# Moving one chunk of every sixteenth edge group from the indirect gather to single-row copies issued by the sync engine, in both message-passing layers

A Trainium2 kernel in Tile, reviewed for correctness before it was run.

## The reference

~~~python
import numpy as np
import jax
import jax.numpy as jnp
def _softmax(x, axis=-1):
    return jax.nn.softmax(x, axis=axis)
def _gelu(x):
    return jax.nn.gelu(x, approximate=True)
def _silu(x):
    return jax.nn.silu(x)
def _sigmoid(x):
    return jax.nn.sigmoid(x)
def _layernorm(x, axis=-1, eps=1e-05):
    m = jnp.mean(x, axis=axis, keepdims=True)
    v = jnp.var(x, axis=axis, keepdims=True)
    return (x - m) / jnp.sqrt(v + eps)
def _scatter_add(tgt, idx, src, axis=0):
    return tgt.at[idx].add(src)
def _segment_sum(src, seg, n):
    return jax.ops.segment_sum(src, seg, n)
kernel_name = 'mk_gnn_preln_d1_gnn_r8_e1dc40'
def setup_inputs(seed: int=0):
    np.random.seed(seed)
    _w = jnp.asarray
    def _rec_inputs():
        import jax
        import jax.numpy as jnp
        _gk = jax.random.key(seed)
        x = -0.000202 + 1 * jax.random.normal(jax.random.fold_in(_gk, 1), (12500, 128), jnp.float32)
        src = jax.random.randint(jax.random.fold_in(_gk, 2), (200000,), 0, 12500, jnp.int32)
        dst = jax.random.randint(jax.random.fold_in(_gk, 3), (200000,), 0, 12500, jnp.int32)
        _o = jnp.argsort(dst, stable=True)
        src = src[_o]
        dst = dst[_o]
        edge_attr_128 = -8.16379e-05 + 0.999858 * jax.random.normal(jax.random.fold_in(_gk, 12), (200000, 128), jnp.float32)
        edge_weight = jax.random.uniform(jax.random.fold_in(_gk, 13), (200000,), jnp.float32, 0.0, 0.999998)
        return (x, src, dst, edge_attr_128, edge_weight)
    x, src, dst, edge_attr_128, edge_weight = _rec_inputs()
    def _L0_gnn_setup():
        import jax, jax.numpy as jnp
        import numpy as np
        N_NODES = 6250
        N_EDGES = 100000
        D = 128
        EPS = 1e-12
        key = jax.random.key(seed)
        ks = jax.random.split(key, 12)
        s = 1.0 / np.sqrt(D)
        return {'node_features': jax.random.normal(ks[0], (N_NODES, D), jnp.float32), 'edge_features': jax.random.normal(ks[1], (N_EDGES, D), jnp.float32), 'src': jax.random.randint(ks[2], (N_EDGES,), 0, N_NODES, jnp.int32), 'dst': jax.random.randint(ks[3], (N_EDGES,), 0, N_NODES, jnp.int32), 'edge_weight_raw': jax.random.uniform(ks[4], (N_EDGES,), jnp.float32), 'W_pool': jax.random.normal(ks[5], (D, D), jnp.float32) * s, 'b_pool': jnp.zeros((D,), jnp.float32), 'W1_self': jax.random.normal(ks[6], (D, D), jnp.float32) * s, 'W1_neigh': jax.random.normal(ks[7], (D, D), jnp.float32) * s, 'b1': jnp.zeros((D,), jnp.float32), 'W2_self': jax.random.normal(ks[8], (D, D), jnp.float32) * s, 'W2_neigh': jax.random.normal(ks[9], (D, D), jnp.float32) * s, 'b2': jnp.zeros((D,), jnp.float32)}
    _L0_gnn_all = _L0_gnn_setup()
    _L0_gnn_in = {k: v for k, v in _L0_gnn_all.items() if k in ('W_pool', 'b_pool', 'W1_self', 'W1_neigh', 'b1', 'W2_self', 'W2_neigh', 'b2')}
    del _L0_gnn_all
    return {'x': x, 'src': src, 'dst': dst, 'edge_attr_128': edge_attr_128, 'edge_weight': edge_weight, 'L0_gnn_W_pool': _L0_gnn_in['W_pool'], 'L0_gnn_b_pool': _L0_gnn_in['b_pool'], 'L0_gnn_W1_self': _L0_gnn_in['W1_self'], 'L0_gnn_W1_neigh': _L0_gnn_in['W1_neigh'], 'L0_gnn_b1': _L0_gnn_in['b1'], 'L0_gnn_W2_self': _L0_gnn_in['W2_self'], 'L0_gnn_W2_neigh': _L0_gnn_in['W2_neigh'], 'L0_gnn_b2': _L0_gnn_in['b2']}
def reference(x, src, dst, edge_attr_128, edge_weight, L0_gnn_W_pool, L0_gnn_b_pool, L0_gnn_W1_self, L0_gnn_W1_neigh, L0_gnn_b1, L0_gnn_W2_self, L0_gnn_W2_neigh, L0_gnn_b2):
    import jax
    import jax.numpy as jnp
    def _L0_gnn_ref(node_features, edge_features, src, dst, edge_weight_raw, W_pool, b_pool, W1_self, W1_neigh, b1, W2_self, W2_neigh, b2):
        import jax, jax.numpy as jnp
        import numpy as np
        N_NODES = 6250
        N_EDGES = 100000
        D = 128
        EPS = 1e-12
        N = node_features.shape[0]
        deg = jax.ops.segment_sum(jnp.ones_like(edge_weight_raw), dst, num_segments=N)
        wsum = jax.ops.segment_sum(edge_weight_raw, dst, num_segments=N)
        w = edge_weight_raw / jnp.maximum(wsum, EPS)[dst]
        feat = jax.nn.relu(node_features @ W_pool + b_pool)
        msg = feat[src] * w[:, None]
        neigh = jax.ops.segment_max(msg, dst, num_segments=N)
        neigh = jnp.where(deg[:, None] > 0, neigh, 0.0)
        rst = node_features @ W1_self + neigh @ W1_neigh + b1
        nrm = jnp.linalg.norm(rst, axis=1, keepdims=True)
        rst = rst / jnp.maximum(nrm, EPS)
        h = jax.nn.relu(rst)
        msg2 = h[src] * w[:, None]
        neigh2 = jax.ops.segment_sum(msg2, dst, num_segments=N) / jnp.maximum(deg, 1.0)[:, None]
        out = jax.nn.relu(h @ W2_self + neigh2 @ W2_neigh + b2)
        return out
    h = jnp.maximum(_layernorm(x, axis=-1), 0.0)
    x = x + _L0_gnn_ref(h, edge_attr_128, src, dst, edge_weight, L0_gnn_W_pool, L0_gnn_b_pool, L0_gnn_W1_self, L0_gnn_W1_neigh, L0_gnn_b1, L0_gnn_W2_self, L0_gnn_W2_neigh, L0_gnn_b2)
    return x
_drawn_inputs = setup_inputs
def setup_inputs(seed=0):
    import zlib
    import numpy as np
    out = dict(_drawn_inputs(seed))
    spreads = {'L0_gnn_b_pool': (0.0, 0.8), 'L0_gnn_b1': (0.0, 0.8), 'L0_gnn_b2': (0.0, 0.1)}
    factors = {'edge_weight': 8.0, 'L0_gnn_W_pool': 8.0, 'L0_gnn_W1_neigh': 8.0, 'L0_gnn_W2_neigh': 8.0}
    for name, (base, spread) in spreads.items():
        noise = np.random.default_rng([zlib.crc32(name.encode()), seed]).standard_normal(out[name].shape)
        drawn = base * np.exp(spread * noise) if base else spread * noise
        out[name] = jnp.asarray(drawn.astype(out[name].dtype))
    for name, factor in factors.items():
        out[name] = (out[name] * factor).astype(out[name].dtype)
    return out
~~~

## The kernel before

This version passed the check below.

Parts that the change does not touch are left out, as marked.

~~~python
from contextlib import ExitStack
import concourse.bass as bass
import concourse.tile as tile
from concourse import mybir
from concourse._compat import with_exitstack
F32 = mybir.dt.float32
BF16 = mybir.dt.bfloat16
I16 = mybir.dt.int16
I32 = mybir.dt.int32
U8 = mybir.dt.uint8
AF = mybir.ActivationFunctionType
OP = mybir.AluOpType
AX = mybir.AxisListType
PSUM = bass.MemoryType.PSUM
DRAM = bass.MemoryType.DRAM
P = 128
D = 128
G = 512
Q = 4
LW = 48
LAG = 4
NEG = -3.0e38
LN_EPS = 1e-5
TINY = 1e-12
PAST = 1 << 20
SLOW_B = 64
BL = 8
XC = 8
FIRST = 17
RING = 8
LATE = 4
EARLY = 3
WIDE = 18
LESS = 3 * WIDE
MID = 14
LEAST = LESS + 4 * MID
TABLES_AT = (8320, 58688)
BURST = 16
HIGH = 1.0e30
KEPT = 4
PAIR = 2
PART = 24
PART_AT = (0, 1, 9, 17)
ADDED = PART_AT[-1] + PART
SCRATCH = 8192
MORE = 3
@with_exitstack
def gnn_kernel(ctx, tc, x, src, dst, ew, w_pool, b_pool, w1s, w1n, b1, w2s, w2n, b2, out):
    nc = tc.nc
    N = x.shape[0]
    E = src.shape[0]
    HI = -(-N // P)
    NP = HI * P
    NF = N // P
    GF, TAIL = divmod(E, G)
    NG = GF + 1
    NT = -(-NG // P)
    RHO = N * G / E
    assert GF > LESS and NT == 4 and TAIL > 0 and TAIL % Q == 0 and E % SLOW_B == 0 and D == x.shape[1]
    const = ctx.enter_context(tc.tile_pool(name="const", bufs=1))
    dram = ctx.enter_context(tc.tile_pool(name="dram", bufs=1, space=DRAM))
    feat_d = dram.tile([NP, D], F32, name="feat_d")
    h_d = dram.tile([NP, D], F32, name="h_d")
    keep_d = dram.tile([NT * P, G], BF16, name="keep_d")
    s_d = dram.tile([2, NP], F32, name="s_d")
    at_d = dram.tile([2 * NT * P, G], I32, name="at_d")
    one_way, other_way = (const.tile([P, NP + LW], F32, name=f"way_{i}") for i in range(2))
# ... lines 68 to 70 left out
    srcT = const.tile([P, NT, Q, P], I32)
    ewT = const.tile([P, NT, Q, P], F32)
    w2T = const.tile([P, NT, Q, P], F32)
    locT = const.tile([P, NT, Q, P], BF16)
    lastT = const.tile([P, NT, Q // 2, P], F32)
    invT = const.tile([P, NT, Q // 2, P], F32)
    bases = const.tile([1, NT * P], I32)
    unfit = const.tile([1, 1], I32)
    W = {name: const.tile([P, D], F32, name=f"w_{name}") for name in ("pool", "1s", "1n", "2s", "2n")}
    b1_all, b2_all = (const.tile([P, D], F32, name=f"b_{i}") for i in range(2))
    bp_all = const.tile([P, D], F32)
    near_ones = const.tile([P, 3 * P], F32)
    ident = near_ones[:, P:2 * P]
    cols = const.tile([P, 2, LW], F32)
    both = ExitStack()
    rp = both.enter_context(tc.tile_pool(name="rows", bufs=1))
    gp = both.enter_context(tc.tile_pool(name="eg", bufs=1))
    prep = ExitStack()
    wk = prep.enter_context(tc.tile_pool(name="n0", bufs=2))
    ps = prep.enter_context(tc.tile_pool(name="n0p", bufs=2, space=PSUM))
# ... lines 91 to 100 left out
    full = [gp.tile([P, Q, D], F32, name=f"gt{k}") for k in range(RING + MORE)]
# ... lines 102 to 108 left out
    assert len(ring) == WIDE and len(mid) == MID and FIRST < WIDE
    def buffer(g, wide):
        if not wide:
            return full[g % len(full)]
        if WIDE <= g < WIDE + 3:
            k = g - WIDE
            return (work(f"f{k}").rearrange("p (q d) -> p q d", d=D) if k < 2 else ewT[:, 1])
        h = g if g < WIDE else g - 3
        if h < LESS:
            return ring[h % WIDE]
        return mid[(h - LESS) % MID] if h < LEAST else full[(h - LEAST) % len(full)]
    dr = rp.tile([P, NT, G + 2], I32)
    er = rp.tile([P, NT, G], F32)
# ... lines 122 to 126 left out
    def load_edges(eng, a, tl, lead, t):
        o, k, row = t * P * G, min(P, GF - t * P), 0
        if lead and t == 0:
            eng.dma_start(tl[0:1, 0, 1:], a[None, 0:G + 1])
            row, o, k = 1, G, k - 1
        for n in (k // 16 * 16, k % 16):
            if n > 0:
                eng.dma_start(
                    tl[row:row + n, t, :],
                    bass.AP(tensor=a.tensor, offset=a.offset + o - lead, ap=[[G, n], [1, G + 2 * lead]]))
            o, row = o + n * G, row + n
        if t == NT - 1:
            r = GF % P
# ... lines 140 to 159 left out
    load_x(0, Q)
    load_edges(nc.scalar, src, sr, 0, 0)
    nc.scalar.dma_start(W["pool"], w_pool)
    nc.scalar.dma_start(bp_all, b_pool[None, :].to_broadcast([P, D]))
    load_x(Q, Q)
    load_edges(nc.scalar, dst, dr, 1, 0)
    load_edges(nc.scalar, ew, er, 0, 0)
    for t0 in range(2 * Q, HI, XC):
        load_x(t0, XC)
    bp_col = rp.tile([P, 1], F32)
    nc.sync.dma_start(bp_col, b_pool[:, None])
    b1_col, b2_col = (rp.tile([P, 1], F32, name=f"b{i}_col") for i in (1, 2))
    ones_w = rp.tile([P, P], F32)
    listed = rp.tile([P, P], I32)
    nc.vector.memset(ones_w, 1.0)
    def load_rest():
        for t in range(1, NT):
            load_edges(nc.sync, src, sr, 0, t)
            yield
        for name, w in (("1s", w1s), ("1n", w1n), ("2s", w2s), ("2n", w2n)):
            nc.sync.dma_start(W[name], w)
            yield
        for tl, b in ((b1_all, b1), (b2_all, b2)):
            nc.sync.dma_start(tl, b[None, :].to_broadcast([P, D]))
# ... lines 184 to 190 left out
    diff = wk.tile([P, 3 * P], F32, bufs=1)
    nc.gpsimd.iota(diff, pattern=[[1, 3 * P]], base=-P, channel_multiplier=-1,
                   allow_small_or_imprecise_dtypes=True)
    nc.gpsimd.iota(cols[:, 0, :], pattern=[[1, LW]], base=0, channel_multiplier=0,
                   allow_small_or_imprecise_dtypes=True)
    nc.gpsimd.iota(cols[:, 1, :], pattern=[[1, LW]], base=1, channel_multiplier=0,
                   allow_small_or_imprecise_dtypes=True)
    need = rp.tile([P, NT], F32)
    nc.gpsimd.iota(need, pattern=[[P, NT]], base=-LAG, channel_multiplier=1,
                   allow_small_or_imprecise_dtypes=True)
    nc.gpsimd.memset(agg1[:, NP:], 0.0)
    nc.vector.tensor_scalar(near_ones, diff, 0.0, None, op0=OP.is_equal)
# ... lines 203 to 205 left out
    late_nodes = rp.tile([P, LATE], F32)
    nc.gpsimd.iota(late_nodes, pattern=[[P, LATE]], base=(HI - LATE) * P, channel_multiplier=1,
                   allow_small_or_imprecise_dtypes=True)
    sums = rp.tile([P, NT + 2], F32)
    counts = rp.tile([P, NT + 2], F32)
    heads = rp.tile([P, NT + 2], F32)
    bad = rp.tile([P, NT, 8], F32)
    for tl in (sums, counts, heads):
        nc.vector.memset(tl, 0.0)
    ones_r = rp.tile([P, G], BF16)
    nc.vector.memset(ones_r, 1.0)
    def work(name, n=G, dtype=F32):
        return rp.tile([P, n], dtype, name=f"r_{name}")
    def columns(get, f, n):
        pt = get()
        for j in range(n):
            nc.tensor.transpose(pt[:, j, :], f[:, j * P:(j + 1) * P], ident)
        return pt[:, :n, :]
    def carried(get, a, t, near, wrap, step):
        pe = get()[:, 0, 0:1]
        nc.tensor.matmul(pe, shift[near], a[:, t + 1:t + 2], start=True, stop=False)
        nc.tensor.matmul(pe, shift[wrap], a[:, t + 1 + step:t + 2 + step], start=False, stop=True)
        return pe
    def backwards(a):
        return bass.AP(tensor=a.tensor, offset=a.offset + G - 1, ap=[list(a.ap[0]), [-1, G]])
    def pairs(a):
        return a.rearrange("p (c two) -> p c two", two=2)
# ... lines 233 to 420 left out
    ones_f = rp.tile([P, 1], F32)
    nc.vector.memset(ones_f, 1.0)
    eps = rp.tile([P, 1], F32)
    nc.vector.memset(eps, LN_EPS)
    def pq():
        return ps.tile([P, Q, P], F32, name="pq")
    def sources():
        for t in range(NT):
            f = wk.tile([P, G], F32, name="sf")
# ... lines 430 to 433 left out
            for layer in range(2):
                row = (layer * NT + t) * P
                place = wk.tile([P, G], I32, name="sa")
# ... lines 437 to 440 left out
    def edges_of(g):
        ne = G if g < GF else TAIL
        return *divmod(g, P), ne, [(j, min(P, ne - j * P)) for j in range(-(-ne // P))]
    def gather(gt, table_d, g, only=None, last=None, besides=()):
        t, r, ne, chunks = edges_of(g)
        limit = {} if last is None else dict(bounds_check=last, oob_is_err=False)
# ... lines 447 to 455 left out
    def raw_stats(r):
        mv = rp.tile([P, Q, 2], F32, name="raw_mv", bufs=3)
        for q in range(Q):
            st = rp.tile([P, 6], F32, name="raw_st", bufs=2)
            nc.vector.bn_stats(st, gts[r][:, q, :])
            nc.vector.bn_aggr(mv[:, q, :], st)
        rstd = rp.tile([P, Q], F32, name="raw_rstd", bufs=3)
        nc.scalar.activation(rstd, mv[:, :, 1], AF.Sqrt, bias=eps)
        raws[r] = mv, rstd
    def raw_scale(r):
        mv, rstd = raws[r]
        nc.vector.reciprocal(rstd, rstd)
        off = rp.tile([P, Q], F32, name="raw_off", bufs=3)
# ... lines 469 to 491 left out
    def split_bias():
        hi, mid = (wk.tile([P, D], BF16, name=f"b_{k}", bufs=1) for k in ("hi", "mid"))
        low, acc = (wk.tile([P, D], F32, name=f"b_{k}", bufs=1) for k in ("low", "acc"))
# ... lines 495 to 501 left out
        rows = wk.tile([P, Q, D], BF16, name="b_rows", bufs=1)
        nc.vector.tensor_copy(rows, acc[:, None, :].to_broadcast([P, Q, D]))
        return rows
    ends = rp.tile([P, 4], F32)
    signs, zero_high = ends[:, 0:1], ends[:, 2:4]
    def sign_tiles():
        turn = wk.tile([P, D], F32, name="b_acc", bufs=1)
# ... lines 509 to 526 left out
    def clip(g, on_scalar):
        t0, n = groups[g]
        pf = pfs.pop(g)
        fr = wk.tile([P, Q, D], F32, name="fr", bufs=3)
# ... lines 531 to 535 left out
    for i in range(len(groups) + 3):
        at = [groups[i - k] if 0 <= i - k < len(groups) else None for k in range(3)]
        if at[1]:
# ... lines 539 to 541 left out
            off = wk.tile([P, Q], F32, name="off")
            nc.vector.tensor_tensor(off, offs.pop(i - 1), rstd, OP.mult)
            xn = wk.tile([P, Q, D], F32, name="xn")
            pt = pts[i - 1] = ps.tile([P, Q, P], F32, name="pt")
# ... lines 546 to 553 left out
        if at[0]:
            t0, n = at[0]
            mv = wk.tile([P, Q, 2], F32, name="mv")
            if n < Q:
                nc.vector.memset(mv, 1.0)
            for q in range(n):
                st = wk.tile([P, 6], F32, name="st")
                nc.vector.bn_stats(st, xs[:, t0 + q, :])
                nc.vector.bn_aggr(mv[:, q, :], st)
            rstd = rstds[i] = wk.tile([P, Q], F32, name="rstd")
            nc.scalar.activation(rstd, mv[:, :, 1], AF.Sqrt, bias=eps)
            offs[i] = ps.tile([P, Q], F32, name="neg")
            nc.vector.tensor_scalar(offs[i], mv[:, :, 0], -1.0, None, op0=OP.mult)
        if at[2]:
# ... lines 568 to 570 left out
            pf = pfs[i - 2] = ps.tile([P, Q, D], F32, name="pf")
# ... lines 572 to 594 left out
        if i == len(groups) - 1:
            w_first, kt_first = (rp.tile([P, G], F32, name=f"r_f{k}") for k in range(2))
# ... lines 597 to 626 left out
    class Columns:
        def __init__(self, engine, copy, ahead_of, table, layer, lists, slot, after, lead, j, every, first, end,
                     even=False, within=8):
            self.engine, self.copy, self.ahead_of = engine, copy, ahead_of
            self.table, self.layer, self.at = table.bitcast(U8), layer, TABLES_AT[layer]
            self.lists, self.slot, self.j = lists, slot, j
            self.place, self.held, self.plan = {}, {}, {}
            self.order, self.ready, self.pending = [], set(), None
            while (g := first + int(len(self.place) * every)) < end:
                part = len(self.place) * every % 1 if even else 0
                self.place[g] = len(self.place) % 2
                span = min(every, within)
                begin = g - int(span) - lead
                steps = P // BURST
                assert begin >= 3
                for turn, step in ((begin - 2, self.load), *((g + k, step) for k, step in after)):
                    self.plan.setdefault(turn, []).append((step, g, 0))
                for k in range(steps):
                    turn = begin + int(k * span / steps + part)
                    self.plan.setdefault(turn, []).append((self.fetch, g, k * BURST))
                    self.order.append((g, k * BURST, turn))
        def takes(self, g):
            return g in self.place
        def column(self, at):
            at = at.with_bounds(min_val=self.at, max_val=self.at + 4 * (N - 1), guaranteed_mod_val=0, out_of_modulus=4)
            return self.table[:, bass.ds(at - self.at, 4)].bitcast(F32)
        def load(self, g, _):
            row = self.layer * NT * P + g
            nc.sync.dma_start(self.lists[self.place[g]], at_d[row:row + 1, self.j * P:(self.j + 1) * P])
            self.ready.add(g)
        def places_of(self, g, r):
            _, self.held[g, r] = nc.values_load_multi_w_load_instructions(
                self.lists[self.place[g]][:, r:r + BURST], [self.engine], min_val=self.at,
                max_val=self.at + 4 * (N - 1),
                skip_runtime_bounds_check_because="sources of edges are nodes, as the gathers have it")
        def fetch(self, g, r):
            if (g, r) not in self.held:
                self.places_of(g, r)
            self.copy(self.slot(g), r, [self.column(at) for at in self.held.pop((g, r))])
            now = next(k for k, o in enumerate(self.order) if o[:2] == (g, r))
            for g2, r2, turn in self.order[now + 1:now + 2]:
                if g2 in self.ready:
                    self.pending = g2, r2
                    if self.ahead_of is not None and (not self.ahead_of or turn == self.order[now][2]):
                        self.ahead()
        def ahead(self):
# ... lines 673 to 675 left out
        def fetch_one(self, i):
            left = self.plan.get(i, [])
            for n, (step, g, r) in enumerate(left):
                if step == self.fetch:
                    del left[n]
                    step(g, r)
                    break
        def turn(self, i, *steps):
            for step, g, r in self.plan.get(i, ()):
                if step in steps:
                    step(g, r)
    def lists_of(k):
        return [listed[at:at + 1, :] for at in (64 * k, 64 * k + 32)]
    def by_scalar(out, in_, **scale):
        nc.scalar.activation(out, in_, AF.Copy, **scale)
    def one_by_one(slot, r, columns_read):
        for e, column in enumerate(columns_read, r):
            by_scalar(slot[:, e:e + 1], column)
    def two_by_two(slot, r, columns_read):
        for e in range(0, BURST, 2):
            nc.vector.scalar_tensor_tensor(slot[:, r + e:r + e + 2], zero_high, columns_read[e],
# ... lines 697 to 701 left out
    def wide1(t):
        return Q if t < (HI - LATE) // Q * Q else PAIR if t < HI - LATE else 1
    def wide2(t):
        return Q if t < NF // Q * Q else 1
    def turns(wide, behind, least=0):
        out = {}
        g = i = 0
        for n in range(HI):
            while g < NG - 1 and (g + 1 - LAG) * RHO < (n - n % wide(n) + wide(n)) * P:
                g += 1
            i = max(i + 1, g + behind, least)
# ... lines 713 to 717 left out
    def window_at(engine, g):
        if g % BL == 0 or engine not in held:
            lo = g // BL * BL
            _, held[engine] = nc.values_load_multi_w_load_instructions(
                bases[0:1, lo:min(lo + BL, NG)], [engine], min_val=0, max_val=N - 1,
                skip_runtime_bounds_check_because="destinations of edges are nodes, as the gathers have it")
        return held[engine][g % BL]
    own = {}
    def linear(ps, t, n, nT, self_w, neigh_w, bias=None):
        po = own.pop(t, None)
        if po is None:
            po = ps.tile([P, D], F32, name="pn")
            linear_own(po, t, self_w, n)
        if bias is not None:
            nc.tensor.matmul(po, ident, bias, start=False, stop=False)
        nc.tensor.matmul(po, nT, W[neigh_w], start=False, stop=True)
        return po
    def linear_own(po, t, self_w, n=1):
        nc.tensor.matmul(po, strided(turned_to[self_w], t, n), W[self_w], start=True, stop=False)
    together = {}
    def nodes1(wk, ps, t, nT, store=True):
        n = wide1(t) if store else 1
        po = linear(ps, t, n, nT, "1s", "1n")
        yield
        r = wk.tile([P, D], F32, name="r", bufs=2)
        nc.vector.tensor_tensor(r, po, b1_all, OP.add)
        yield
        sq = wk.tile([P, D], F32, name="sq", bufs=1)
        ss = wk.tile([P, 1], F32)
# ... lines 747 to 753 left out
        else:
            if t % n == 0:
                together["h"] = wk.tile([P, n, D], F32, name=f"h{n}", bufs=2)
# ... lines 757 to 764 left out
        ph = ps.tile([P, P], F32, name="pn")
# ... lines 766 to 776 left out
    def quad1(wk, pn, t):
        po = linear_quad(pn, t, agg1, "1s", "1n")
        yield
        sq = wk.tile([P, G], F32, name="sq4", bufs=1)
        hT = wk.tile([P, G], F32, name="hT4", bufs=1)
# ... lines 782 to 798 left out
        h = wk.tile([P, G], F32, name="sq4", bufs=1).rearrange("p (q d) -> p q d", d=D)
        nc.scalar.activation(h, ph, AF.Copy)
        nc.sync.dma_start(runs(h_d, t, Q, Q), in_runs(h, Q))
    def quad2(wk, pn, t, xr):
        po = linear_quad(pn, t, agg2, "2s", "2n")
        yield
        oT = wk.tile([P, G], F32, name="oT4", bufs=1)
# ... lines 806 to 808 left out
        for q in range(Q):
            nc.tensor.transpose(pt[:, q, :], strided(oT, q, Q), ident)
        yield
        o = wk.tile([P, Q, D], F32, name="o4", bufs=2)
        nc.vector.tensor_tensor(o, pt, xr, OP.add)
        nc.sync.dma_start(runs(out, t, Q, Q), in_runs(o, Q))
    def x_rows(wk, t, n, bufs):
        xr = wk.tile([P, n, D], F32, name=f"xr{n}", bufs=bufs)
        if n > 1:
            nc.sync.dma_start(in_runs(xr, n), runs(x, t, n, n))
        else:
            (q, p, view), = rows_of(x, t, 1)
            nc.sync.dma_start(xr[:p], view)
        return xr
    def nodes2(wk, ps, t, n, nT, xr):
# ... lines 824 to 826 left out
        if t % n == 0:
            together["o"] = wk.tile([P, n, D], F32, name=f"o{n}", bufs=2)
# ... lines 829 to 838 left out
    with tc.manual_schedule(), tc.tile_pool(name="ew", bufs=3) as wk, \
            tc.tile_pool(name="ep", bufs=3, space=PSUM) as ps:
        jobs = [(due, job(lambda: ps.tile([P, Q, P], F32, name="pq", bufs=1), t)) for due, job, t in background()]
        def side_step():
            while jobs:
# ... lines 844 to 846 left out
                elif i < due:
                    break
        pms, scs, sels, prs, rws, pas = ({} for _ in range(6))
        bycol = []
        for k, engine, copy, j, every, first in ((0, mybir.EngineType.DVE, two_by_two, 1, 8, FIRST + 16),
                                                 (1, mybir.EngineType.Activation, one_by_one, 2, 4.25, FIRST + 13)):
            def slot(g, j=j):
                return buffer(g, True)[:, j, :]
            def multiplied(g, _, j=j, slot=slot):
                nc.tensor.matmul(pms[g][:, j * P:(j + 1) * P], W["pool"], slot(g), start=True, stop=True)
            def cut(g, _, k=k, j=j):
                part = pms[g][:, j * P:(j + 1) * P]
                for sign, some in ((1.0, part),) if k else ((-1.0, pairs(part)[:, :, 0]), (1.0, pairs(part)[:, :, 1])):
                    nc.scalar.activation(some, some, AF.Relu, bias=bp_col, scale=sign)
            bycol.append(Columns(engine, copy, k == 0, one_way, 0, lists_of(k), slot,
                                 ((0, multiplied), (0, cut)), 1, j, every, first, NG - 1))
            bycol[-1].multiplied, bycol[-1].cut = multiplied, cut
        two_pr = ps.tile([P, 2, Q // 2, D], F32, bufs=1)
        turn = turns(wide1, 6)
        busy = {}
        def keep_tile():
            return wk.tile([P, KEPT, G], BF16, name="kt", bufs=2)
        def begin_node():
            if i in turn:
                n = turn[i]
                if wide1(n) < Q:
                    st = nodes1(wk, ps, n, strided(agg1, n, wide1(n)))
# ... lines 874 to 880 left out
        def due(k):
            return i - k if 0 <= i - k < NG else None
        def window_copy(g):
            if g is not None:
                at = window_at(mybir.EngineType.Activation, g).with_bounds(
                    min_val=first_of(g), max_val=N - 1, guaranteed_mod_val=0, out_of_modulus=1)
                nc.scalar.activation(agg1[:, bass.ds(at, LW)], pas.pop(g), AF.Copy)
        def node_stage(k):
            if (i, k) in busy:
# ... lines 890 to 895 left out
        def pq():
            return ps.tile([P, Q, P], F32, name="pq", bufs=1)
        def pn():
            return ps.tile([P, Q, P], F32, name="pn")
        keep_rows(2, keep_tile())
        carry = NEG
        for i in range(max(turn) + 6):
            if i == NG - 8:
                h_late = work("f0")
                early = [er[:, e].rearrange("p (q d) -> p q d", d=D) for e in range(EARLY)]
                nc.vector.memset(er[:, :EARLY], 0.0)
            if i >= NG:
                window_copy(due(5))
            node_stage(5)
            node_stage(-7)
            if i % KEPT == 0 and i and i + 2 < NG:
                keep_rows(i + 2, keep_tile())
            if FIRST <= i < NG:
                gts[i] = gather(buffer(i, True), feat_d, i, besides=bycol)
            if i + 1 < NG:
                weight_rows(i + 1, wk.tile([P, G], F32, name="gs", bufs=2))
            if i < NG:
                pms[i] = ps.tile([P, G], F32, name="pm", bufs=3)
            if i < FIRST:
                if i > 0:
                    nc.scalar.activation(pms[i], raws.pop(i).rearrange("p q n -> p (q n)"), AF.Relu, bias=bp_col)
                if i + 1 < FIRST:
                    raw_columns(pn, i + 1)
                if i + 2 < FIRST:
                    raw_scale(i + 2)
                    raw_norm(i + 2)
                if i + 1 < FIRST:
                    raw_back(i + 1)
            elif i < NG:
                gt = gts.pop(i)
                for c in bycol:
                    c.turn(i, c.multiplied, c.cut)
                for j, k in reversed(edges_of(i)[3]):
                    if any(c.j == j and c.takes(i) for c in bycol):
                        continue
                    nc.tensor.transpose(pms[i][:, j * P:j * P + k], gt[:k, j, :], ident[:k, :k])
            if NG - 2 <= i < NG:
                window_copy(due(5))
            g = due(3)
            if g is not None:
                t, r, ne, chunks = pairs_of(g)
                rws[g] = wk.tile([P, Q // 2, D], F32, name="rows", bufs=2)
                pr = prs.pop(g)
                for j, k in chunks:
                    nc.scalar.activation(rws[g][:k, j, :], pr[:k, j, :], AF.Copy, scale=invT[:k, t, j, r:r + 1])
            g = due(1)
            if g is not None:
                ne = edges_of(g)[2]
                kt, pm = kts.pop(g), pms.pop(g)
                nc.vector.tensor_tensor_scan(pm[:, :ne], kt[:, :ne], pm[:, :ne], carry,
                                             op0=OP.add, op1=OP.max)
            def pick():
                t, r, ne, chunks = pairs_of(due(3))
                n, k = len(chunks), chunks[-1][1]
                sel = sels[due(3)] = wk.tile([P, Q // 2, LW], F32, name="sel", bufs=2)
                for a, b, k in ((0, n, P),) if ne == G else [(j, j + 1, k) for j, k in chunks]:
                    nc.vector.tensor_tensor(sel[:k, a:b, :], cols[:k, 1:2, :].to_broadcast([k, b - a, LW]),
                                            lastT[:k, t, a:b, r:r + 1].to_broadcast([k, b - a, LW]), OP.is_equal)
            for c in bycol[:1]:
                c.ahead()
            if due(3) is not None:
                pick()
            if g is not None:
                carry = pm[:, ne - 1:ne]
                sc = scs[g] = wk.tile([P, G // 2], F32, name="sc", bufs=2)
# ... lines 966 to 970 left out
            if i < NG:
                n = edges_of(i)[2]
                rows = pms[i] if i else gts[i].rearrange("p q n -> p (q n)")
                nc.vector.tensor_tensor(pms[i][:, :n], rows[:, :n], ws.pop(i)[:, :n], OP.mult)
                gts.pop(i, None)
            node_stage(1)
            node_stage(3)
# ... lines 978 to 982 left out
            if g is not None:
                prs[g] = two_pr[:, g % 2]
                sc = scs.pop(g)
                for j, k in pairs_of(g)[3]:
                    nc.tensor.transpose(prs[g][:k, j, :], sc[:, j * P:j * P + k], ident)
            if i < NG - 2:
                window_copy(due(5))
            g = due(4)
            if g is not None:
                chunks = pairs_of(g)[3]
                pas[g] = ps.tile([P, D], F32, name="pn")[:, :LW]
                rows, sel = rws.pop(g), sels.pop(g)
                for j, k in chunks:
                    nc.tensor.matmul(pas[g], rows[:k, j, :], sel[:k, j, :], start=j == 0,
                                     stop=j == len(chunks) - 1)
            if i >= NG - 2:
                begin_node()
            n = HI - 2 + i - NG
            if n in (HI - 2, HI - 1) and turn.get(i + 5) == n:
                own[n] = ps.tile([P, G], F32, name="pm", bufs=3)[:, :D]
                linear_own(own[n], n, "1s")
            node_stage(2)
            if i + 1 < FIRST:
                raw_product(pq, i + 1)
            if i + 3 < FIRST:
                raw_stats(i + 3)
            if i >= FIRST and i % 3:
                side_step()
            for c in bycol:
                c.turn(i, c.load, c.fetch)
        assert not busy
        i = NG
        side_step()
        for e in range(EARLY):
            gather(early[e], h_d[:(HI - LATE) * P], e, last=(HI - LATE) * P - 1)
    with tc.manual_schedule(), tc.tile_pool(name="ew2", bufs=3) as wk, \
            tc.tile_pool(name="ep2", bufs=2, space=PSUM) as ps:
        place = ps.tile([P, 2, Q, PART], F32, bufs=1)
        hit, iota = place[:, 0], place[:, 1]
        flip = ps.tile([P, 2, P], F32, bufs=1)
        for j, at in enumerate(PART_AT):
            nc.vector.tensor_copy(iota[:, j, :], cols[:, 0, at:at + PART])
        bycol = []
        for k, engine, copy, j, every, first in ((0, mybir.EngineType.DVE, two_by_two, 1, 3, 13),
                                                 (1, mybir.EngineType.Activation, one_by_one, 2, 3.5, 14)):
            def slot(g, j=j):
                return buffer(g, False)[:, j, :]
            def turned(g, _, k=k, slot=slot):
                nc.tensor.transpose(flip[:, k], slot(g), ident)
            def back(g, _, k=k, slot=slot):
                by_scalar(slot(g), flip[:, k], **({} if k else {"scale": signs}))
            bycol.append(Columns(engine, copy, False if k else None, other_way, 1, lists_of(k), slot,
                                 ((-2, turned), (0, back)), 4, j, every, first, NG - 5, True, 5))
            bycol[-1].turned, bycol[-1].back = turned, back
        nc.vector.memset(agg2, 0.0)
        ss, pas, xrs = ({} for _ in range(3))
        def places(g):
            t, r, _, _ = edges_of(g)
            nc.vector.tensor_tensor(hit, iota, locT[:, t, :, r:r + 1].to_broadcast([P, Q, PART]), OP.is_equal)
        def weighted(g):
            t, r, _, _ = edges_of(g)
            ss[g] = wk.tile([P, Q, PART], F32, name="s")
            nc.vector.tensor_tensor(ss[g], hit, w2T[:, t, :, r:r + 1].to_broadcast([P, Q, PART]), OP.mult)
        def window_product(g):
            chunks = edges_of(g)[3]
            pas[g] = ps.tile([P, ADDED], F32, name="pa", bufs=3)
            gt, s = gts.pop(g), ss.pop(g)
            for j, k in reversed(chunks):
                nc.tensor.matmul(pas[g][:, PART_AT[j]:PART_AT[j] + PART], gt[:k, j, :], s[:k, j, :],
                                 start=j == len(chunks) - 1, stop=j == 0, skip_group_check=True)
        def window_add(g, at):
            n = ADDED if g < GF else PART_AT[len(edges_of(g)[3]) - 1] + PART
            nc.vector.tensor_tensor(agg2[:, bass.ds(at, n)], pas.pop(g)[:, :n], agg2[:, bass.ds(at, n)], OP.add)
        sbs = []
        for e in range(EARLY):
            sbs.append(wk.tile([P, G], I32, name=f"sb{e}", bufs=1))
            nc.sync.dma_start(sbs[e], src[None, e * G:(e + 1) * G].to_broadcast([P, G]))
        def early_groups():
            for e in range(EARLY):
# ... lines 1062 to 1066 left out
                pl = ps.tile([P, Q, D], F32, name="pl", bufs=1)
# ... lines 1068 to 1075 left out
                yield
                gts[e] = early[e]
                window_product(e)
                yield
                _, at = nc.values_load_multi_w_load_instructions(
                    bases[0:1, e:e + 1], [mybir.EngineType.DVE], min_val=0, max_val=N - 1,
                    skip_runtime_bounds_check_because="destinations of edges are nodes, as the gathers have it")
                window_add(e, at[0])
                yield
        turn = turns(wide2, 3, 2 * EARLY * (Q + 6))
        late, quads = None, {}
        def pn():
            return ps.tile([P, Q, P], F32, name="pn")
        def quad_stage(k):
            if (i, k) in quads:
                next(quads.pop((i, k)), None)
        first_groups = early_groups()
        for i in range(max(turn) + 2):
            for c in bycol:
                c.turn(i, c.load)
            if EARLY <= i < NG:
                gts[i] = gather(buffer(i, False), h_d, i, besides=bycol)
                places(i)
            for c in bycol[:1]:
                c.ahead()
                c.fetch_one(i)
            if EARLY <= i < NG:
                weighted(i)
            if i + 4 in turn:
                n = turn[i + 4]
                if n % wide2(n) == 0:
                    xr = x_rows(wk, n, wide2(n), 2)
# ... lines 1108 to 1112 left out
            quad_stage(3)
            for c in bycol[:1]:
                c.ahead()
                c.fetch_one(i)
            if i in turn:
                n, xr = turn[i], xrs.pop(turn[i])
                if wide2(n) < Q:
                    late = nodes2(wk, ps, n, 1, strided(agg2, n, 1), xr)
# ... lines 1121 to 1129 left out
            quad_stage(2)
            if i >= EARLY and i % 2:
                next(first_groups, None)
            if i == NG - 1:
                for n in (HI - 2, HI - 1):
                    own[n] = flip[:, 0] if n % 2 else ps.tile([P, Q, D], F32, name="pl", bufs=1)[:, 0]
                    linear_own(own[n], n, "2s")
            g = i - 2
            if EARLY <= g < NG:
                window_add(g, window_at(mybir.EngineType.DVE, g))
            for c in bycol[:1]:
                c.ahead()
            for c in bycol:
                c.turn(i, c.turned)
            for c in bycol[1:]:
                c.fetch_one(i)
            for c in bycol:
                c.turn(i, c.back)
            for c in bycol:
                c.turn(i, c.fetch)
        assert late is None and not quads
    both.close()
    def each_edge(wk, body):
        with tc.For_i(0, E, SLOW_B) as e0:
            si = wk.tile([1, SLOW_B], I32)
            di = wk.tile([1, SLOW_B], I32)
            wb = wk.tile([P, SLOW_B], F32)
            nc.sync.dma_start(si, src[None, bass.ds(e0, SLOW_B)])
            nc.sync.dma_start(di, dst[None, bass.ds(e0, SLOW_B)])
            nc.sync.dma_start(wb, ew[None, bass.ds(e0, SLOW_B)].to_broadcast([P, SLOW_B]))
            for i in range(SLOW_B):
                s = nc.vector.value_load(si[0:1, i:i + 1], min_val=0, max_val=N - 1)
                d = nc.vector.value_load(di[0:1, i:i + 1], min_val=0, max_val=N - 1)
                body(bass.ds(s, 1), bass.ds(d, 1), wb[:, i:i + 1])
    flag = nc.values_load(unfit[0:1, 0:1], min_val=0, max_val=P)
    with tc.If(flag > 0):
        with tc.tile_pool(name="gt", bufs=1) as tp, tc.tile_pool(name="gw", bufs=2) as wk, \
                tc.tile_pool(name="gp", bufs=2, space=PSUM) as ps:
# ... lines 1168 to 1174 left out
            for t0, n in node_groups():
                c = slice(t0 * P, (t0 + n) * P)
                k = n * P
                s1 = wk.tile([P, Q * P], F32)
                nc.vector.tensor_scalar(s1[:, :k], acc[:, c], TINY, None, op0=OP.max)
                nc.vector.reciprocal(s1[:, :k], s1[:, :k])
                s2 = wk.tile([P, Q * P], F32)
# ... lines 1182 to 1188 left out
            tab = tp.tile([P, NP], F32)
            bp_col = tp.tile([P, 1], F32)
            nc.sync.dma_start(bp_col, b_pool[:, None])
            for t in range(HI):
                (q, p, view), = rows_of(x, t, 1)
                xr = wk.tile([P, D], F32, name="gx")
                nc.vector.memset(xr, 0.0)
                nc.sync.dma_start(xr[:p, :], view[:, 0, :])
                st = wk.tile([P, 6], F32)
                mv = wk.tile([P, 2], F32)
# ... lines 1199 to 1204 left out
                pt = ps.tile([P, P], F32)
                nc.tensor.transpose(pt, xr, ident)
                nc.scalar.activation(h0T[:, t, :], pt, AF.Relu)
            for t0, n in node_groups():
                pf = ps.tile([P, Q * P], F32)
                nc.tensor.matmul(pf[:, :n * P], W["pool"], flat[:, t0 * P:(t0 + n) * P],
                                 start=True, stop=True)
                nc.scalar.activation(tab[:, t0 * P:(t0 + n) * P], pf[:, :n * P], AF.Relu, bias=bp_col)
            nc.vector.memset(acc, NEG)
            def scaled(i, t, acc):
                sb = wk.tile([P, P], F32)
                nc.sync.dma_start(sb, s_d[i:i + 1, t * P:(t + 1) * P].to_broadcast([P, P]))
                nT = wk.tile([P, P], F32)
# ... lines 1218 to 1233 left out
_INS = ["x", "src", "dst", "edge_weight", "L0_gnn_W_pool", "L0_gnn_b_pool", "L0_gnn_W1_self",
        "L0_gnn_W1_neigh", "L0_gnn_b1", "L0_gnn_W2_self", "L0_gnn_W2_neigh", "L0_gnn_b2"]
def build(inputs):
# ... lines 1237 to 1241 left out
    for name in _INS:
        a = np.ascontiguousarray(inputs[name])
        arrays[f"in_{name}"] = a
        args.append(nc.dram_tensor(f"in_{name}", a.shape, mybir.dt.from_np(a.dtype),
                                   kind="ExternalInput").ap())
    args.append(nc.dram_tensor("out", inputs["x"].shape, F32, kind="ExternalOutput").ap())
# ... lines 1248 to 1255 left out
~~~

## The change

The indirect gathers on the GpSimd queue limit both edge loops. The change therefore lifts chunk 3 of every sixteenth group out of them. A new `Rows` class loads the chunk's 128 source indices into one row of `listed`, reads them eight at a time into sync-engine registers, and copies each row of `feat_d` or `h_d` into a dedicated tile `by_row` over the turns before the group is due. `chunk_of` then gives the transpose of layer 1 and the window product of layer 2 this tile in place of the gathered chunk.

~~~diff
--- before.py
+++ after.py
@@ -37,8 +37,9 @@
 TABLES_AT = (8320, 58688)
 BURST = 16
 HIGH = 1.0e30
 KEPT = 4
+EIGHT = 8
 PAIR = 2
 PART = 24
 PART_AT = (0, 1, 9, 17)
 ADDED = PART_AT[-1] + PART
@@ -170,8 +171,10 @@
     nc.sync.dma_start(bp_col, b_pool[:, None])
     b1_col, b2_col = (rp.tile([P, 1], F32, name=f"b{i}_col") for i in (1, 2))
     ones_w = rp.tile([P, P], F32)
     listed = rp.tile([P, P], I32)
+    row_list = listed[96:97, :]
+    by_row = rp.tile([P, D], F32)
     nc.vector.memset(ones_w, 1.0)
     def load_rest():
         for t in range(1, NT):
             load_edges(nc.sync, src, sr, 0, t)
@@ -683,8 +686,31 @@
         def turn(self, i, *steps):
             for step, g, r in self.plan.get(i, ()):
                 if step in steps:
                     step(g, r)
+    class Rows:
+        def __init__(self, table, j, every, first, end):
+            self.table, self.j = table, j
+            self.groups = set(range(first, end, every))
+            self.step = P // (every - 2)
+            self.plan = {}
+            for g in self.groups:
+                for r in range(0, P, EIGHT):
+                    self.plan.setdefault(g - every + 2 + r // EIGHT * (every - 3) // (P // EIGHT), []).append((g, r))
+        def takes(self, g):
+            return g in self.groups
+        def turn(self, i):
+            for g, r in self.plan.get(i, ()):
+                if r == 0:
+                    at = g * G + self.j * P
+                    nc.sync.dma_start(row_list, src[None, at:at + P])
+                _, rows = nc.values_load_multi_w_load_instructions(
+                    row_list[:, r:r + EIGHT], [mybir.EngineType.SP], min_val=0, max_val=N - 1,
+                    skip_runtime_bounds_check_because="sources of edges are nodes, as the gathers have it")
+                for e, row in enumerate(rows, r):
+                    nc.sync.dma_start(by_row[e:e + 1, :], self.table[bass.ds(row, 1), :])
+    def chunk_of(fetched, gt, g, j):
+        return by_row if fetched.takes(g) and fetched.j == j else gt[:, j, :]
     def lists_of(k):
         return [listed[at:at + 1, :] for at in (64 * k, 64 * k + 32)]
     def by_scalar(out, in_, **scale):
         nc.scalar.activation(out, in_, AF.Copy, **scale)
@@ -860,8 +886,9 @@
                     nc.scalar.activation(some, some, AF.Relu, bias=bp_col, scale=sign)
             bycol.append(Columns(engine, copy, k == 0, one_way, 0, lists_of(k), slot,
                                  ((0, multiplied), (0, cut)), 1, j, every, first, NG - 1))
             bycol[-1].multiplied, bycol[-1].cut = multiplied, cut
+        fetched = Rows(feat_d, 3, 16, FIRST + 31, NG - 4)
         two_pr = ps.tile([P, 2, Q // 2, D], F32, bufs=1)
         turn = turns(wide1, 6)
         busy = {}
         def keep_tile():
@@ -910,9 +937,9 @@
             node_stage(-7)
             if i % KEPT == 0 and i and i + 2 < NG:
                 keep_rows(i + 2, keep_tile())
             if FIRST <= i < NG:
-                gts[i] = gather(buffer(i, True), feat_d, i, besides=bycol)
+                gts[i] = gather(buffer(i, True), feat_d, i, besides=[*bycol, fetched])
             if i + 1 < NG:
                 weight_rows(i + 1, wk.tile([P, G], F32, name="gs", bufs=2))
             if i < NG:
                 pms[i] = ps.tile([P, G], F32, name="pm", bufs=3)
@@ -932,9 +959,9 @@
                     c.turn(i, c.multiplied, c.cut)
                 for j, k in reversed(edges_of(i)[3]):
                     if any(c.j == j and c.takes(i) for c in bycol):
                         continue
-                    nc.tensor.transpose(pms[i][:, j * P:j * P + k], gt[:k, j, :], ident[:k, :k])
+                    nc.tensor.transpose(pms[i][:, j * P:j * P + k], chunk_of(fetched, gt, i, j)[:k, :], ident[:k, :k])
             if NG - 2 <= i < NG:
                 window_copy(due(5))
             g = due(3)
             if g is not None:
@@ -1007,8 +1034,9 @@
             if i + 3 < FIRST:
                 raw_stats(i + 3)
             if i >= FIRST and i % 3:
                 side_step()
+            fetched.turn(i)
             for c in bycol:
                 c.turn(i, c.load, c.fetch)
         assert not busy
         i = NG
@@ -1033,8 +1061,9 @@
                 by_scalar(slot(g), flip[:, k], **({} if k else {"scale": signs}))
             bycol.append(Columns(engine, copy, False if k else None, other_way, 1, lists_of(k), slot,
                                  ((-2, turned), (0, back)), 4, j, every, first, NG - 5, True, 5))
             bycol[-1].turned, bycol[-1].back = turned, back
+        fetched = Rows(h_d, 3, 16, 24, NG - 4)
         nc.vector.memset(agg2, 0.0)
         ss, pas, xrs = ({} for _ in range(3))
         def places(g):
             t, r, _, _ = edges_of(g)
@@ -1047,9 +1076,9 @@
             chunks = edges_of(g)[3]
             pas[g] = ps.tile([P, ADDED], F32, name="pa", bufs=3)
             gt, s = gts.pop(g), ss.pop(g)
             for j, k in reversed(chunks):
-                nc.tensor.matmul(pas[g][:, PART_AT[j]:PART_AT[j] + PART], gt[:k, j, :], s[:k, j, :],
+                nc.tensor.matmul(pas[g][:, PART_AT[j]:PART_AT[j] + PART], chunk_of(fetched, gt, g, j)[:k, :], s[:k, j, :],
                                  start=j == len(chunks) - 1, stop=j == 0, skip_group_check=True)
         def window_add(g, at):
             n = ADDED if g < GF else PART_AT[len(edges_of(g)[3]) - 1] + PART
             nc.vector.tensor_tensor(agg2[:, bass.ds(at, n)], pas.pop(g)[:, :n], agg2[:, bass.ds(at, n)], OP.add)
@@ -1093,9 +1122,9 @@
         for i in range(max(turn) + 2):
             for c in bycol:
                 c.turn(i, c.load)
             if EARLY <= i < NG:
-                gts[i] = gather(buffer(i, False), h_d, i, besides=bycol)
+                gts[i] = gather(buffer(i, False), h_d, i, besides=[*bycol, fetched])
                 places(i)
             for c in bycol[:1]:
                 c.ahead()
                 c.fetch_one(i)
@@ -1144,8 +1173,9 @@
             for c in bycol[1:]:
                 c.fetch_one(i)
             for c in bycol:
                 c.turn(i, c.back)
+            fetched.turn(i)
             for c in bycol:
                 c.turn(i, c.fetch)
         assert late is None and not quads
     both.close()
~~~

## The check

The check is the build for the chip, then a run in the instruction-level simulator with its race detector on. The run must end, and the outputs must be finite and agree with the reference within bounds. The ways it can end:

A. it passes
B. a data race: two accesses to the same memory (SBUF, PSUM or DRAM) that nothing orders, a PSUM bank conflict among them
C. a semaphore race: a wait that different increments can meet, or an increment or clear that is not ordered with a wait and can change what the wait sees
D. deadlock or hang: instructions wait on each other for ever, whether the build finds the cycle, the simulator stops, or the run times out
E. NaN or inf turns up in an output or on the way
F. wrong values: finite, but they differ from the reference by more than the check allows
G. a read of memory that was never written or still holds another tile's data, or an access out of bounds
H. the build refuses the kernel: no space, an operand or instruction that the hardware rules do not allow, or a check of the builder such as low-precision accumulation
I. the chip stops the program with an error

## The review, before the run

**The index list (least trust).** The new list is `row_list = listed[96:97, :]`. The existing column fetchers get theirs from `lists_of(k)`, which returns `listed[at:at + 1, :] for at in (64 * k, 64 * k + 32)`. For k = 0 these are rows 0 and 32; for k = 1 they are rows 64 and 96. Row 96 is therefore also the second list of the Activation-engine `Columns`. That list is in use, because `self.place[g] = len(self.place) % 2` alternates between the two. Both users write all 128 entries.

Lifetimes in layer 1, with GF = 390, NG = 391 and FIRST = 17:

- `Rows(feat_d, 3, 16, 48, NG - 4)`: group 48 loads its list at turn 48 - 14 = 34. It reads r = 0 and 8 at turn 34, r = 16 at turn 35, r = 24 at turn 36, and so on to turn 46.
- Activation `Columns` start at group 30 with `every` 4.25, giving 30, 34, 38, 42, 47, 51. Groups 34, 42 and 51 take place 1. `begin` is g - 5 and the load is at g - 7, so group 42 loads row 96 at turn 35.

At turn 35 `fetched.turn(i)` runs first and reads r = 16. Then `c.turn(i, c.load, c.fetch)` overwrites row 96 from `at_d`. At turn 36 the sync engine loads r = 24..31 from that row. The contents are no longer node indices. By the bounds in `places_of` they are SBUF addresses, from 8320 to 8320 + 4·12499 = 58316.

These values go into `self.table[bass.ds(row, 1), :]` on `feat_d`, which has NP = 12544 rows. Only a source of at most 1055 keeps the address below 12544, about 8% of nodes. Eight in a row will practically never do so. `skip_runtime_bounds_check_because` removes the guard on the loaded values, so the DMA is given addresses far past the end of `feat_d`.

Ordering does not rescue this. Both users go through the same tile, so the overwrite is ordered after the r = 16 read and before the r = 24 read. The result is a well-ordered read of the wrong contents, not a race on `listed`.

The reverse damage follows later. Rows group 80 loads row 96 at turn 66, while Activation group 68 (place 1) still has fetches due that turn. Node indices would then serve as column addresses. In layer 2, `TABLES_AT[1]` is 58688, so every foreign entry would be outside `h_d`.

**`by_row`.** There is one buffer. It is written from turn g - 14 to g - 2 and read at turn g in layer 1; the next group starts writing at g + 2. In layer 2 the product must precede `window_add(i - 2)`, and `fetched.turn(i)` comes after that call. The two uses do not overlap. All 128 rows are written: sixteen bursts of eight, with offsets (k·13)//16 running from 0 to 12.

**Shapes and chunks.** The last fetched group is at most NG - 5, so the TAIL group is never taken and chunk 3 is always full. `by_row[:k, :]` has the same [128, 128] F32 layout as `gt[:, j, :]`. Column users own chunks 1 and 2, so chunk 3 has no second owner. `besides=[*bycol, fetched]` supplies the `takes` and `j` that the existing skip pattern uses. `self.step` is unused.

**PSUM.** There is no new PSUM tile. The start and stop flags of the window product still go by chunk order.

**Tables.** `h_d` is a tracked tile, so row reads wait for its stores. `feat_d` is complete before row fetching begins.

**Queues and registers.** Each turn adds at most two bursts of eight row DMAs on the sync queue. Program order gives no cycle. Eight live registers is half of what `BURST` uses elsewhere.

**Space.** `by_row` adds 512 bytes per partition to a crowded SBUF. The hard-coded table addresses belong to the earlier `const` pool and should not move. A refusal for space cannot be ruled out from the lines shown.

**How it shows first.** The out-of-range row read at turn 36 precedes any output comparison. If the simulator let the address run into neighbouring DRAM, the symptom could instead be NaN from unwritten `h_d`, an unordered access to it, or plain wrong values.

Chances: A 2%, B 5%, C 1%, D 2%, E 6%, F 9%, G 68%, H 6%, I 1%.

Forecast: G

## The result

The version read memory that it had not written, or went out of bounds.

~~~text
OOBError: RegAP byte_offset=13434880 out of bounds for memref feat_d_60 with byte size max_offset=6422528
~~~

## The repair

A later version passed the same check. Against the failing version:

~~~diff
--- before.py
+++ after.py
@@ -166,19 +166,19 @@
     load_edges(nc.scalar, dst, dr, 1, 0)
     load_edges(nc.scalar, ew, er, 0, 0)
     for t0 in range(2 * Q, HI, XC):
         load_x(t0, XC)
     bp_col = rp.tile([P, 1], F32)
     nc.sync.dma_start(bp_col, b_pool[:, None])
     b1_col, b2_col = (rp.tile([P, 1], F32, name=f"b{i}_col") for i in (1, 2))
     ones_w = rp.tile([P, P], F32)
     listed = rp.tile([P, P], I32)
-    row_list = listed[96:97, :]
+    row_list = listed[16:17, :]
     by_row = rp.tile([P, D], F32)
     nc.vector.memset(ones_w, 1.0)
     def load_rest():
         for t in range(1, NT):
             load_edges(nc.sync, src, sr, 0, t)
             yield
         for name, w in (("1s", w1s), ("1n", w1n), ("2s", w2s), ("2n", w2n)):
             nc.sync.dma_start(W[name], w)
             yield
~~~

## Why

**The cause.** The new index list and an existing one are the same row of one tile. The change adds `row_list = listed[96:97, :]`. The existing lists come from `return [listed[at:at + 1, :] for at in (64 * k, 64 * k + 32)]`, which for the Activation fetcher (k = 1) gives rows 64 and 96. `self.place[g] = len(self.place) % 2` puts every second group of that fetcher on row 96.

The two users store different quantities there. `Rows` stores node indices from `src`. `Columns.load` stores entries of `at_d`, which `column` reads as SBUF addresses between `self.at` and `self.at + 4 * (N - 1)`, so 8320 + 4·node in layer 1.

**The order of events.**
- The first row-fetched group is FIRST + 31 = 48. It loads its list at turn 34 and takes r = 0 and 8 there, r = 16 at turn 35 and r = 24 at turn 36.
- The Activation fetcher's groups are 30, 34, 38, 42 and so on. Group 42 is the fourth, so it has place 1, row 96. Its `begin` is 42 - 4 - 1 = 37, and its load is at turn 35.
- In turn 35 `fetched.turn(i)` comes before `c.turn(i, c.load, c.fetch)`, so r = 16 is still good and the overwrite follows it.
- From turn 36 `Rows` reads addresses and uses them as row numbers in `self.table[bass.ds(row, 1), :]`.

**The tool's numbers agree.** A row of `feat_d` is 128 F32 values, 512 bytes. The limit 6422528 / 512 = 12544 = NP rows. The offset 13434880 / 512 = 26240, which is no node. But 26240 - 8320 = 17920 = 4·4480, and 4480 is a valid node. The bad row number has exactly the form of a layer 1 address-list entry.

`max_val=N - 1` did not stop it, because the load also passes `skip_runtime_bounds_check_because`. The stated reason, that sources are nodes, holds for `src` but not for the overwritten row.

**The repair.** It is one line: `row_list = listed[16:17, :]`. `lists_of` uses rows 0, 32, 64 and 96, so row 16 belongs to `Rows` alone in the lines shown. That is a cure: the register now holds node indices, and the bounds check remains skipped as before. The same line serves layer 2, where row 96 would also have been shared. There the first fetched group, 24, loads its list at turn 10, while Activation group 17 (place 1) loaded at turn 8 and starts fetching at turn 10.

The passing run also shows that `by_row`, `chunk_of`, the fetch schedule and the added space needed no change.

**Not settled.** The message names no loop trip. Turn 36 comes from counting the plan, and the failing read could be a later one whose predecessors happened to be small. The reverse damage, `Columns` reading node indices as addresses, never surfaced in the run shown.

## On a chip

Very likely real harm: the code skips the runtime bounds check on the loaded values, so the sync engine's DMA would be given addresses millions of bytes past the end of `feat_d` and `by_row` would not get the rows it should hold, or the DMA would abort if it used an invalid address, which the Trainium skill's page "Debugging Trainium Hangs" gives as the likely cause of an aborted DMA. This rests on the code and that page; nothing was run on a chip.

## The review in hindsight

The review was right on the letter, the line and the mechanism. The deciding step was evaluating `lists_of` for k = 1 and finding row 96 in both users. It then laid the two plans side by side to find the load at turn 35 between the reads at turns 35 and 36. Converting the foreign entries to 8320 + 4·node showed that nearly all would lie outside the 12544 rows, which separated an out-of-bounds access from wrong values. It also argued that both users go through one tile, so the overwrite is ordered and B does not come first; the run agrees.

One statement is looser than it sounds. For the reverse damage it says Activation group 68 "still has fetches due that turn". `fetch` calls `ahead` after each burst for this fetcher, so the indices of the first of the two bursts in turn 66 were probably taken in turn 65, and only the last burst would be hit. The body of `ahead` is left out, and the forecast did not depend on it.

## What to carry to other kernels

When a change takes a slice of a scratch tile that already exists, expand every expression that yields slices of that tile into numbers and look for a shared one. Ordered accesses to a shared slice raise no race; whichever owner reads after the other's write gets the other's data. Where a runtime bounds check is skipped because of what a list is said to hold, check that nothing else writes that list between its load and its last read. Dividing a reported byte offset by the row size can tell whose value it was.
